# A change to a kernel

A Trainium2 kernel in raw Bass. Each change is traced through the code before it is run; then its result is given, and at the end why.

## The inputs

From the reference program:

~~~python
kernel_name = 'mk_gnn_resnorm_d4_gnn_r8_1ff638'
~~~

The reference program's inputs, by name, type and shape:

~~~text
x: float32 [6250, 256]
src: int32 [100000]
dst: int32 [100000]
L0_gnn_W1: float32 [256, 256]
L0_gnn_att_src1: float32 [4, 64]
L0_gnn_att_dst1: float32 [4, 64]
L0_gnn_b1: float32 [256]
L0_gnn_W2: float32 [256, 64]
L0_gnn_att_src2: float32 [1, 64]
L0_gnn_att_dst2: float32 [1, 64]
L0_gnn_b2: float32 [64]
L0_gnn_Wf: float32 [64, 256]
L0_gnn_bf: float32 [256]
L1_gnn_W1: float32 [256, 128]
L1_gnn_a1: float32 [1, 256]
L1_gnn_W2: float32 [256, 128]
L1_gnn_a2: float32 [1, 256]
L2_gnn_Wq: float32 [256, 256]
L2_gnn_bq: float32 [256]
L2_gnn_Wk: float32 [256, 256]
L2_gnn_bk: float32 [256]
L2_gnn_Wv: float32 [256, 256]
L2_gnn_bv: float32 [256]
L2_gnn_Wo: float32 [256, 256]
L2_gnn_bo: float32 [256]
L3_gnn_W1: float32 [256, 128]
L3_gnn_b1: float32 [128]
L3_gnn_g1: float32 [128]
L3_gnn_be1: float32 [128]
L3_gnn_W2: float32 [128, 64]
L3_gnn_b2: float32 [64]
L3_gnn_g2: float32 [64]
L3_gnn_be2: float32 [64]
L3_gnn_Wfc: float32 [448, 256]
L3_gnn_bfc: float32 [256]
~~~

## The kernel

This version passes the check below. Parts that the changes do not touch are left out, as marked.

~~~python
import concourse.bass as bass
from concourse import mybir
from concourse.alu_op_type import AluOpType as ALU
from contextlib import ExitStack
F32 = mybir.dt.float32
BF16 = mybir.dt.bfloat16
F16 = mybir.dt.float16
I32 = mybir.dt.int32
I16 = mybir.dt.int16
ACT = mybir.ActivationFunctionType
AX = mybir.AxisListType
P = 128
# ... lines 13 to 17 left out
NPAD = NW * P
PAD_ROW = NPAD - 1
GE = P
NSLOT = -(-((E + WIN * (GE - 1)) // GE + 1) // 32) * 32
NBT = NSLOT // 8
# ... lines 23 to 34 left out
def wait(eng, sem, count):
    if isinstance(count, int) and count <= 0:
        return
    eng.wait_ge(sem, count)
class Link:
    def __init__(self, eng, sem):
        self.eng, self.sem, self.n = eng, sem, 0
    def __call__(self, ins):
        self.n += 1
        ins.then_inc(self.sem, 1)
        self.eng.wait_ge(self.sem, self.n)
def apart(eng, sem, count, passed):
    wait(eng, sem, count)
    eng.sem_inc(passed, 1)
def bc(ap, shape):
    return ap.to_broadcast(shape)
class Memory:
# ... lines 52 to 63 left out
    def sem(self, name):
        sem = self.nc.alloc_semaphore(f"{self.stage}_{name}")
# ... lines 66 to 114 left out
def sort_edges(nc, c, name, key_d, other_d, acc, Y, lows, codes, order, tables, scratch, kept, degree, blank, early):
    in_y, in_acc = Region(Y), Region(acc)
    low_t, window_t, code_t, other_t = (in_y.take(RB * P) for _ in range(4))
    place = in_y.take(NSLOT)
# ... lines 119 to 124 left out
    before = in_y.take(P)
    through = in_y.take(P)
    free_y = in_y.used
    with ExitStack() as stack:
# ... lines 129 to 138 left out
        s_empty, s_loaded, s_low, s_code, s_wide, s_step, s_turned, s_copied, s_stored, s_made = (m.sem(x) for x in (
            "empty", "loaded", "low", "code", "wide", "step", "turned", "copied", "stored", "made"))
        with nc.Block() as block:
            @block.sync
            def _(sp):
# ... lines 144 to 149 left out
                if early is not None:
# ... lines 151 to 157 left out
            def _(pool):
# ... lines 159 to 168 left out
                if blank is not None:
# ... lines 170 to 202 left out
    with ExitStack() as stack:
# ... lines 204 to 223 left out
        s_marks, s_counted, s_count, s_sums, s_step, s_ends, s_turned, s_end, s_end1, s_windows = (m.sem(x) for x in (
            "marks", "counted", "count", "sums", "step", "ends", "turned", "end", "end1", "windows"))
        s_hot, s_started, s_starts, s_prefix = (m.sem(x) for x in ("hot", "started", "starts", "prefix"))
        with nc.Block() as block:
            @block.vector
            def _(dve):
                def marks(t, b):
                    wait(dve, s_counted, t - 1)
                    dve.tensor_tensor(window1[b], bc(lane16[:, 0:WIN].rearrange("p (k w) -> p k w", k=1), [P, 8, WIN]),
                                      bc(window_t[:, bass.ds(t * 8, 8)].rearrange("p (k w) -> p k w", w=1), [P, 8, WIN]), ALU.is_equal)
                    for k in range(8):
                        last = dve.tensor_scalar(low1[b][:, k, :], lane16[:, 0:P], low_t[:, bass.ds(t * 8 + k, 1)], None, ALU.is_equal)
# ... lines 236 to 238 left out
                with dve.Fori(1, NB // 2) as i:
# ... lines 240 to 244 left out
                if degree is not None:
# ... lines 246 to 277 left out
                for (a0, a1), ps in zip(cuts(), ps_a):
                    link(dve.scalar_tensor_tensor(place[:, a0:a1], window[:, a0:a1], -float(P), ps[:, 0:a1 - a0], ALU.mult, ALU.add))
                for (a0, a1), ps in zip(cuts(), ps_b):
                    link(dve.tensor_copy(total[:, a0:a1], ps[:, 0:a1 - a0]))
                link(dve.tensor_tensor(place, place, total, ALU.subtract))
                link(dve.tensor_tensor_scan(starts, total, bc(c.zero[:, :], [P, NSLOT]), -1.0, ALU.add, ALU.add))
                link(dve.tensor_tensor(place, place, starts, ALU.add))
            @block.tensor
            def _(pe):
# ... lines 287 to 293 left out
                with pe.Fori(1, NB // 2 - 1) as i:
# ... lines 295 to 318 left out
    with ExitStack() as stack:
# ... lines 320 to 345 left out
        s_step, s_passed = m.sem("step"), m.sem("passed")
        def batches(eng, step):
            step(0, 0)
            step(1, 1)
            with eng.Fori(1, NB // 2 - 1) as i:
                step(i * 2, 0)
                step(i * 2 + 1, 1)
            step(NB - 2, 0)
            step(NB - 1, 1)
        def exists(t):
            return not isinstance(t, int) or t < NB
# ... lines 357 to 361 left out
        with nc.Block() as block:
            @block.sync
            def _(sp):
                def fetch(t, b):
                    if not isinstance(t, int) or t > 1:
                        apart(sp, s_turned, t - 1, s_passed)
                        apart(sp, s_earlier, t * 8 - 8, s_passed)
                    for to, frm in ((low_row[b], lows), (code_row[b], codes)):
                        sp.dma_start(to, frm[bass.ds(t * 8, 8), :].rearrange("k e -> (k e)").rearrange("(a n) -> a n", a=1).to_broadcast([P, 8 * P])).then_inc(s_rows[b], 16)
                batches(sp, fetch)
            @block.vector
            def _(dve):
                def arrived(t, b):
                    dve.wait_ge(s_rows[b], t * 16 + (32 - 16 * b))
                def earlier_in_chunk(t, b):
                    for k in range(8):
                        dve.scalar_tensor_tensor(same[:, k, :], code_row[b][:, k * P:(k + 1) * P], code_t[:, bass.ds(t * 8 + k, 1)], before,
                                                 ALU.is_equal, ALU.mult, accum_out=earlier[b][:, k:k + 1]).then_inc(s_earlier, 1)
                def step(t, b):
                    n = 1 - b
                    now, then = exists(t) and not (isinstance(t, int) and t < 0), exists(t + 1)
# ... lines 383 to 398 left out
                    if then:
                        dve.tensor_tensor(window1[n], bc(lane16[:, 0:WIN].rearrange("p (k w) -> p k w", k=1), [P, 8, WIN]),
                                          bc(window_t[:, bass.ds(u * 8, 8)].rearrange("p (k w) -> p k w", w=1), [P, 8, WIN]), ALU.is_equal)
                    def low_marks(k0, k1):
                        for k in range(k0, k1):
                            last = dve.tensor_scalar(low1[n][:, k, :], lane16[:, 0:P], low_t[:, bass.ds(u * 8 + k, 1)], None, ALU.is_equal)
# ... lines 405 to 427 left out
                    if now:
                        for k in range(8):
# ... lines 430 to 433 left out
                            dve.tensor_scalar(row1[b][:, k, :], lane16[:, 0:P], row[b][:, k:k + 1], other_t[:, bass.ds(t * 8 + k, 1)],
# ... lines 435 to 437 left out
                step(-1, 1)
                batches(dve, step)
# ... lines 440 to 449 left out
                link(dve.scalar_tensor_tensor(order.place[:, :], empty, 1024.0, place, ALU.mult, ALU.add))
                link(dve.tensor_copy(order.window[:, LEAD:LEAD + NSLOT], window))
                link(dve.scalar_tensor_tensor(value, window, 8192.0, order.place[:, :], ALU.mult, ALU.add))
            @block.scalar
            def _(act):
                def step(t, b):
                    act.wait_ge(s_prefix, t + 1)
                    wait(act, s_start, t - 1)
                    act.activation(ahead[b].rearrange("p k w -> p (k w)")[:, WIN:8 * WIN], ps_r[b][:, WIN:8 * WIN], ACT.Copy).then_inc(s_ahead, 1)
                batches(act, step)
            @block.tensor
            def _(pe):
# ... lines 462 to 481 left out
                def put(t, b, k):
                    pe.wait_ge(s_hot, t * 8 + (k + 1))
                    first, final = isinstance(t, int) and t == 0 and k == 0, isinstance(t, int) and t == NB - 1 and k == 7
# ... lines 485 to 487 left out
                def step(t, b):
                    if exists(t + 1):
                        prefix(t + 1, 1 - b)
                    for k in range(5):
                        put(t, b, k)
                    if exists(t + 1):
                        starts(t + 1, 1 - b)
                    for k in range(5, 8):
                        put(t, b, k)
                prefix(0, 0)
                starts(0, 0)
                batches(pe, step)
    with ExitStack() as stack:
# ... lines 501 to 514 left out
        s_id, s_place, s_stored, s_read, s_row, s_equal, s_begins, s_begun, s_flags, s_turns, s_kept, s_step = (m.sem(x) for x in (
            "id", "place", "stored", "read", "row", "equal", "begins", "begun", "flags", "turns", "kept", "step"))
# ... lines 517 to 520 left out
        with nc.Block() as block:
            @block.sync
            def _(sp):
# ... lines 524 to 532 left out
                for q, o in enumerate((P, 2 * P - 1, P - 1)):
                    sp.dma_start(heads[0:NBT, q:q + 1, :].rearrange("t a k -> t (a k)"), scratch[o // P * P:o // P * P + NSLOT * P].rearrange("(t k e) -> t k e", k=8, e=P)[:, :, o % P], allow_slow_non_contiguous=True).then_inc(s_row, 16)
                sp.wait_ge(s_place, 2)
                for d, p, b in by_chunk_d(tables.place, P):
                    sp.dma_start(d, place_t[p, b, :]).then_inc(s_kept, 16)
                for d, t in zip(kept, (order.row[:, 0:NSLOT], order.place[:, :], order.window[:, :])):
                    sp.dma_start(d, t).then_inc(s_kept, 16)
                sp.wait_ge(s_flags, 3)
                for d, p, b in by_chunk_d(tables.flags, 3 * P):
                    sp.dma_start(d, flag[p, b, :, :].rearrange("p b q e -> p b (q e)")).then_inc(s_kept, 16)
                sp.wait_ge(s_turns, 3)
                sp.dma_start(tables.turns, turns[0:NBT, :]).then_inc(s_kept, 16)
                sp.wait_ge(s_kept, 128)
            @block.tensor
            def _(pe):
                for ps, x, s in ((ps_i, value, s_id), (ps_p, order.place[:, :], s_place)):
# ... lines 549 to 558 left out
            def _(dve):
# ... lines 560 to 563 left out
                for k, (to, ps, s) in enumerate(((node_t, ps_i, s_id), (place_t, ps_p, s_place))):
# ... lines 565 to 583 left out
                link(dve.tensor_tensor(links[0:NBT, 0, :], heads[0:NBT, 0, :], heads[0:NBT, 2, :], ALU.is_equal))
                link(dve.tensor_tensor(links[0:NBT, 1, :], heads[0:NBT, 0, :], heads[0:NBT, 1, :], ALU.is_equal))
                for q in range(2):
                    dve.tensor_scalar(turns[0:NBT, 1 + q:17:2], links[0:NBT, q, :], HUGE, -HUGE, ALU.mult, ALU.add).then_inc(s_turns, 1)
                dve.sem_inc(s_turns, 1)
                dve.wait_ge(s_begun, 3)
                if order.begins is not None:
                    dve.tensor_scalar(order.begins[:, 0:512], ps_b[0][:, :], -HUGE, None, ALU.mult)
                    dve.tensor_scalar(order.begins[:, 512:NSLOT], ps_b[1][:, 0:NSLOT - 512], -HUGE, None, ALU.mult)
def linear(nc, c, stage, sources, weights, bias, width, drain_v, drain_a, tables=(), table_by=""):
    with ExitStack() as stack:
# ... lines 595 to 598 left out
        tile = m.sb("tile", [P, 2, max([c0 + n for _, c0, n in tables] + [1])])
# ... lines 600 to 605 left out
        with nc.Block() as block:
            @block.tensor
            def _(pe):
# ... lines 609 to 614 left out
                def product(w, b):
                    pe.wait_ge(s_turned, w + 1)
                    if drain_v is not None:
                        wait(pe, s_v, w - 1)
                    if drain_a is not None:
                        wait(pe, s_a, w - 1)
                    for a0, a1 in cuts:
                        for k, (x, c0, n) in enumerate(sources):
                            last = pe.matmul(ps_o[b][:, a0:a1], turned[0:n, b, k, :], weights[k][0:n, a0:a1],
                                             start=k == 0, stop=k == K - 1 and bias is None)
                        if bias is not None:
# ... lines 626 to 632 left out
                with pe.Fori(1, NW // 2 - 1) as i:
# ... lines 634 to 641 left out
            def _(act):
# ... lines 643 to 648 left out
                def drain(w, b):
                    if drain_a is None:
                        return
                    act.wait_ge(s_product, w + 1)
                    if "a" in table_by:
                        wait(act, s_stored[b], (w // 2) * (16 * len(tables)) if isinstance(w, int) else (w - b) * (8 * len(tables)))
# ... lines 655 to 660 left out
                with act.Fori(1, NW // 2 - 1) as i:
# ... lines 662 to 669 left out
            def _(dve):
                def drain(w, b):
                    if drain_v is None:
                        return
                    dve.wait_ge(s_a if drain_a is not None else s_product, w + 1)
                    if "v" in table_by:
                        wait(dve, s_stored[b], (w // 2) * (16 * len(tables)) if isinstance(w, int) else (w - b) * (8 * len(tables)))
                    drain_v(dve, ps_o[b], w, tile[:, b, :]).then_inc(s_v, 1)
                def fetch(w, b):
                    wait(dve, s_t, w - 1)
                    for k, (x, c0, n) in enumerate(sources):
                        last = dve.tensor_copy(fetched[:, b, k, 0:n], x[:, bass.ds(w, 1), c0:c0 + n].rearrange("p a n -> p (a n)"))
                    last.then_inc(s_fetched, 1)
                fetch(0, 0)
                fetch(1, 1)
                fetch(2, 0)
                drain(0, 0)
                fetch(3, 1)
                drain(1, 1)
                with dve.Fori(1, NW // 2 - 1) as i:
                    fetch(i * 2 + 2, 0)
                    drain(i * 2, 0)
                    fetch(i * 2 + 3, 1)
# ... lines 693 to 695 left out
            if tables:
                @block.sync
                def _(sp):
                    def store(w, b):
                        if "v" in table_by:
                            sp.wait_ge(s_v, w + 1)
                        if "a" in table_by:
                            sp.wait_ge(s_a, w + 1)
                        for table, c0, n in tables:
                            rows = table.rearrange("(w p) n -> w p n", p=P)
                            sp.dma_start(rows[bass.ds(w, 1), :, :].rearrange("w p n -> (w p) n"), tile[:, b, c0:c0 + n]).then_inc(s_stored[b], 16)
                    with sp.Fori(0, NW // 2) as i:
                        store(i * 2, 0)
                        store(i * 2 + 1, 1)
                    for b in range(2):
                        sp.wait_ge(s_stored[b], 16 * len(tables) * (NW // 2))
class Windows:
    def __init__(self, nc, order, engine_type, first, U):
        self.nc, self.order, self.engine_type, self.first, self.U = nc, order, engine_type, first, U
        self.values = None
    def load(self, t0):
        _, self.values = self.nc.values_load_multi_w_load_instructions(
            self.order.window[0:1, bass.ds(t0 * 8 + (self.first + LEAD), self.U * 8)], engines=(self.engine_type,), min_val=0, max_val=NW - 1,
            skip_runtime_bounds_check_because="a window's number is a count of windows, at most WIN")
    def at(self, j, chunk):
        return self.values[j * 8 + chunk - self.first]
def aligned(x, multiple):
    return -(-x // multiple) * multiple
def attention_pass(nc, c, stage, order, tables, table, width, acc, Y, H, C, kind, node=None, value_c0=0, queries=None, early=None):
    guarded, dot, gat = kind in ("gat", "dot"), kind == "dot", kind == "gat"
    CW = C + 2 if gat else C + 1
    R, HC = H * CW, H * C
    RING = 2 if dot else 4
    U = RING
    K9 = 9
    H9 = H * K9
    SEQ = 2 * K9
    ROW = 256
    NODES = 0 if dot else (2 * H if gat else H)
    NARG = 2 if gat else 1
    with ExitStack() as stack:
        m = Memory(nc, stack, stage)
        in_y = Region(Y)
        rows = in_y.take(RING * 8, width).rearrange("p (r k) n -> p r k n", k=8)
        summand = in_y.take(16, R).rearrange("p (b k) n -> p b k n", k=8)
        index = m.sb("index", [P, RING, 8], I32)
        place_row = [m.sb(f"place_row{b}", [P, 8 * P], F16) for b in range(2)]
        turned = [m.sb(f"turned{b}", [P, 8 * P], F32 if dot else BF16) for b in range(2)]
        onehot = [m.sb(f"onehot{b}", [P, 8, P]) for b in range(2)]
        argument = [m.sb(f"argument{b}", [P, NARG, H, 8]) for b in range(2)]
        ps_u = [m.ps(f"ps_u{b}", [P, 512]) for b in range(4)]
        if dot:
            product = [m.sb(f"product{b}", [P, 2, HC]) for b in range(2)]
            ps_q = [m.ps(f"ps_q{b}", [P, 512]) for b in range(2)]
        else:
            spread = [m.sb(f"spread{b}", [P, 8, NODES]) for b in range(2)]
            raw = m.sb("raw", [P, H, 8])
            ps_n = m.ps("ps_n", [P, 512])
        if guarded:
            flags = [m.sb(f"flags{b}", [P, 3 * P], BF16) for b in range(2)]
            turns = [m.sb(f"turns{b}", [1, H * SEQ + 1]) for b in range(2)]
            joined = [m.sb(f"joined{b}", [P, H, K9]) for b in range(2)]
            forward = m.sb("forward", [P, P])
            local = m.sb("local", [P, P])
            widened = m.sb("widened", [P, P])
            peak = m.sb("peak", [P, P])
            row_forward = m.sb("row_forward", [1, H * SEQ])
            row_peak = [m.sb(f"row_peak{b}", [1, H * SEQ + 1]) for b in range(2)]
            fall = m.sb("fall", [1, H])
            fade = [m.sb(f"fade{b}", [P, H]) for b in range(2)]
            ps_l = m.ps("ps_l", [P, 512])
            ps_r = m.ps("ps_r", [P, 512])
        s_rows = [m.sem(f"rows{g}") for g in range(RING * (4 if dot else 1))]
        s_place = [m.sem(f"place{b}") for b in range(2)]
        s_flags = [m.sem(f"flags{b}") for b in range(2)]
        (s_index, s_turned, s_onehot, s_at_node, s_spread, s_raw, s_logit, s_joined, s_product, s_query, s_weight, s_summand, s_summed, s_added,
         s_flat, s_forward, s_local, s_ends, s_row_forward, s_row_peak, s_fall, s_columns, s_fade, s_widened, s_peak, s_back, s_argument, s_own,
         s_faded, s_ready, s_early, s_passed, s_passed_pe, s_passed_sp, s_passed_act) = (m.sem(x) for x in (
            "index", "turned", "onehot", "at_node", "spread", "raw", "logit", "joined", "product", "query", "weight", "summand", "summed", "added",
            "flat", "forward", "local", "ends", "row_forward", "row_peak", "fall", "columns", "fade", "widened", "peak", "back", "argument", "own",
            "faded", "ready", "early", "passed", "passed_pe", "passed_sp", "passed_act"))
        def lives(t):
            return not isinstance(t, int) or 0 <= t < NBT
        def fetched(eng, t, r, pair=None):
            if dot:
                eng.wait_ge(s_rows[r * 4 + pair], t * 16 + (32 - r * 16))
# ... lines 782 to 801 stand in the diff
                n_early = early(sp, s_early) if early is not None else 0
                def fetch(t, j):
# ... lines 804 to 810 stand in the diff
                        for h in range(H):
                            sp.dma_start(flags[b][h * K9:h * K9 + 8, :], tables.flags[bass.ds(t * 8, 8), :]).then_inc(s_flags[b], 16)
# ... lines 813 to 819 stand in the diff
            def _(pool):
                pool.memset(acc[:, 0:NW * R], 0.0).then_inc(s_ready, 1)
                if guarded:
                    for b in range(2):
                        pool.memset(row_peak[b][:, :], -HUGE).then_inc(s_ready, 1)
                        pool.memset(turns[b][:, :], -HUGE).then_inc(s_ready, 1)
                        pool.memset(flags[b][:, :], 0.0).then_inc(s_ready, 1)
                        pool.memset(joined[b][:, :, :], 0.0).then_inc(s_ready, 1)
                def gather(t, j):
                    r = j % RING
                    apart(pool, s_index, t + 1, s_passed)
                    for k in range(8):
                        if k % 2 == 0 and (not isinstance(t, int) or t >= RING):
                            apart(pool, s_summand, t * 4 + (k // 2 + 1 - RING * 4), s_passed)
                        pool.indirect_dma_start(
                            out=rows[:, r, k, :], out_offset=None, in_=table,
                            in_offset=bass.IndirectOffsetOnAxis(ap=index[:, r, k:k + 1], axis=0),
                        ).then_inc(s_rows[r * 4 + k // 2] if dot else s_rows[r], 16)
                batches(pool, gather)
            @block.tensor
            def _(pe):
                windows = None if kind == "neg" and node is None else Windows(nc, order, mybir.EngineType.PE, 4 if dot else 8, U)
                def of_node(t, j):
                    if not lives(t):
                        return
                    pe.wait_ge(s_turned, t + 1)
                    wait(pe, s_spread, t)
                    for k in range(8):
                        last = pe.matmul(ps_n[:, k * 3 * NODES:(k + 1) * 3 * NODES], turned[t % 2 if isinstance(t, int) else j % 2][:, k * P:(k + 1) * P],
                                         node[:, bass.ds(windows.at(windows_j, 8 + k), 1), 0:3 * NODES].rearrange("p a n -> p (a n)"), start=True, stop=True)
                    last.then_inc(s_at_node, 1)
                def query(t, b, pair, chunk):
                    if not lives(t):
                        return
                    pe.wait_ge(s_turned, t + 1)
                    wait(pe, s_product, t * 4 + (pair - 1))
                    for j in range(2):
                        k = pair * 2 + j
                        last = pe.matmul(ps_q[pair % 2][:, j * HC:(j + 1) * HC], turned[b][:, k * P:(k + 1) * P],
                                         queries[:, bass.ds(windows.at(windows_j, chunk + j), 1), :].rearrange("p a n -> p (a n)"), start=True, stop=True)
                    last.then_inc(s_query, 1)
                def sums(t, b, k):
                    if not lives(t):
                        return
                    pe.wait_ge(s_summand, t * 4 + (k // 2 + 1))
                    if k == 0:
                        pe.wait_ge(s_onehot, t + 1)
                    wait(pe, s_added, t * 8 + (k - 3))
                    pe.matmul(ps_u[k % 4][:, 0:R], onehot[b][:, k, :], summand[:, b, k, :], start=True, stop=True).then_inc(s_summed, 1)
                def flat(t, b):
                    if lives(t):
                        apart(pe, s_joined, t + 1, s_passed_pe)
                        if not isinstance(t, int) or t > 0:
                            apart(pe, s_fade, t, s_passed_pe)
                        pe.transpose(ps_l[0:H9, 0:P], joined[b][:, :, :].rearrange("p h k -> p (h k)"), c.ident[:, :]).then_inc(s_flat, 1)
                def ends(t, b):
                    if not lives(t):
                        return
                    apart(pe, s_local, t + 1, s_passed_pe)
                    apart(pe, s_argument, t, s_passed_pe) if not isinstance(t, int) or t > 0 else apart(pe, s_ready, 9, s_passed_pe)
                    for k, e in enumerate((0, P - 1)):
                        pe.matmul(ps_r[0:1, ROW + 1 + k:ROW + 1 + k + H * SEQ:2], local[0:H9, e:e + 1], c.ident[0:H9, 0:H9], start=True, stop=True)
                    pe.matmul(ps_r[0:1, ROW:ROW + H * SEQ:SEQ], c.ones[0:1, 0:1], row_peak[1 - b][:, SEQ - 2:H * SEQ:SEQ], start=True, stop=True).then_inc(s_ends, 1)
                def columns(t, b):
                    if not lives(t):
                        return
                    apart(pe, s_fall, t + 1, s_passed_pe)
                    apart(pe, s_onehot, t + 1, s_passed_pe)
                    for k in range(2):
                        pe.matmul(ps_r[0:H9, 128 + k:129 + k], row_peak[b][:, 1 + k:k + H * SEQ:2], c.ones[0:1, 0:1], start=True, stop=True)
                    pe.matmul(ps_l[:, 256:256 + H], onehot[b][0:1, 0, :], fall[0:1, :], start=True, stop=True).then_inc(s_columns, 1)
                def back(t, b):
                    if not lives(t):
                        return
                    apart(pe, s_peak, t + 1, s_passed_pe)
                    pe.transpose(ps_r[:, 0:H9], peak[0:H9, :], c.ident[0:H9, 0:H9]).then_inc(s_back, 1)
                windows_j = 0
                def step(t, j):
                    nonlocal windows_j
                    windows_j = j
                    b, n = j % 2, 1 - j % 2
                    if not dot:
                        of_node(t + 1, j + 1)
                    sums(t - 1, n, 0)
                    sums(t - 1, n, 1)
                    if dot:
                        query(t, b, 2, 4)
                        query(t, b, 3, 6)
                        sums(t - 1, n, 2)
                        sums(t - 1, n, 3)
                        flat(t, b)
                    elif gat:
                        flat(t, b)
                        sums(t - 1, n, 2)
                        sums(t - 1, n, 3)
                    else:
                        sums(t - 1, n, 2)
                        sums(t - 1, n, 3)
                    if guarded:
                        ends(t, b)
                    sums(t - 1, n, 4)
                    sums(t - 1, n, 5)
                    if guarded:
                        columns(t, b)
                    sums(t - 1, n, 6)
                    if guarded:
                        back(t, b)
                    if dot:
                        query(t + 1, n, 0, 8)
                        query(t + 1, n, 1, 10)
                    sums(t - 1, n, 7)
                windows.load(-1)
                windows_j = 0
                if dot:
# ... lines 934 to 937 left out
                batches(pe, step, NBT + 1, windows)
            @block.scalar
            def _(act):
# ... lines 941 to 951 left out
                def step(t, j):
                    if guarded:
                        fading(t, j % 2)
                    weights(t, j % 2)
                batches(act, step)
            @block.vector
            def _(dve):
                windows = Windows(nc, order, mybir.EngineType.DVE, -12, U)
                def stage_index(t, r):
                    if lives(t):
                        dve.tensor_copy(index[:, r, :], order.row[:, bass.ds(t * 8, 8)]).then_inc(s_index, 1)
                def turn(t, b):
                    if lives(t):
                        dve.wait_ge(s_place[b], t * 8 + (16 - b * 8))
                        wait(dve, s_query if dot else s_at_node, t * 4 - 4 if dot else t - 1)
                        dve.tensor_scalar(turned[b][:, :], place_row[b][:, :], c.lane_p[:, :], None, ALU.is_equal).then_inc(s_turned, 1)
                def mark(t, b):
                    if lives(t):
                        wait(dve, s_summed, t * 8 - 8)
                        dve.tensor_tensor(onehot[b][:, :, :], bc(c.lane[:, :].rearrange("p (k n) -> p k n", k=1), [P, 8, P]),
                                          bc(order.place[:, bass.ds(t * 8, 8)].rearrange("p (k n) -> p k n", n=1), [P, 8, P]), ALU.is_equal).then_inc(s_onehot, 1)
# ... lines 973 to 982 left out
                def add(t, k, chunk, j):
                    if not lives(t):
                        return
                    mine = acc[:, bass.ds(windows.at(j, chunk) * R, R)]
# ... lines 987 to 992 left out
                def fade_first(t, b, chunk, j):
                    if not lives(t):
                        return
                    part = acc[:, bass.ds(windows.at(j, chunk) * R, R)].rearrange("p (h n) -> p h n", h=H)
# ... lines 997 to 1003 left out
                def meet(t, b, r):
                    if lives(t):
# ... lines 1006 to 1008 left out
                        if gat:
                            dve.tensor_tensor(argument[b][:, 1, :, :], spread[b][:, :, H:2 * H].rearrange("p k h -> p h k"),
                                              bc(order.begins[:, bass.ds(t * 8, 8)].rearrange("p (h k) -> p h k", h=1), [P, H, 8]), ALU.add).then_inc(s_own, 1)
# ... lines 1012 to 1061 left out
                def subtract(t, b):
# ... lines 1063 to 1066 left out
                    if dot:
                        dve.tensor_tensor(argument[b][:, 0, :, :], joined[b][:, :, 0:8], highest, ALU.subtract).then_inc(s_argument, 1)
                    else:
                        dve.wait_ge(s_own, t + 1)
                        dve.tensor_tensor(argument[b][:, :, :, :], argument[b][:, :, :, :], bc(highest.rearrange("p (a h) k -> p a h k", a=1), [P, 2, H, 8]), ALU.subtract).then_inc(s_argument, 1)
                def step(t, j):
                    b, n, r = j % 2, 1 - j % 2, j % RING
                    rp = (j - 1) % RING
                    if dot:
                        multiply(t, b, r, 0)
                        add(t - 2, 4, -12, j)
                        reduce(t, b, 0)
                        add(t - 2, 5, -11, j)
                        multiply(t, b, r, 1)
                        weigh(t - 1, n, rp, 0)
                        reduce(t, b, 1)
                        multiply(t, b, r, 2)
                        add(t - 2, 6, -10, j)
                        reduce(t, b, 2)
                        add(t - 2, 7, -9, j)
                        multiply(t, b, r, 3)
                        weigh(t - 1, n, rp, 1)
                        reduce(t, b, 3)
                        turn(t + 1, n)
                    else:
                        sum_parts(t, b)
                        weigh(t - 1, n, rp, 0)
                        add(t - 2, 4, -12, j)
                        meet(t, b, r)
                        add(t - 2, 5, -11, j)
                        weigh(t - 1, n, rp, 1)
                        leak(t, b)
                        add(t - 2, 6, -10, j)
                        if gat:
                            join(t, b)
                        add(t - 2, 7, -9, j)
                    mark(t, b)
                    weigh(t - 1, n, rp, 2)
                    if guarded:
                        scan_forward(t, b)
                        fade_first(t - 1, n, -8, j)
                        scan_back(t, b)
                    add(t - 1, 0, -8, j)
                    if guarded:
                        row_scan_forward(t, b)
                    weigh(t - 1, n, rp, 3)
                    if guarded:
                        row_scan_back(t, b)
                    add(t - 1, 1, -7, j)
                    if guarded:
                        drop(t, b)
                    add(t - 1, 2, -6, j)
                    if guarded:
                        widen(t, b)
                    add(t - 1, 3, -5, j)
                    if guarded:
                        top(t, b)
                    if not dot:
                        turn(t + 2, b)
                    if lives(t):
                        stage_index(t + RING, r)
                    if guarded:
                        subtract(t, b)
                for t in range(RING):
                    stage_index(t, t)
                dve.wait_ge(s_ready, 9 if guarded else 1)
                turn(0, 0)
                if not dot:
                    turn(1, 1)
                batches(dve, step, NBT + 2, windows)
def sum_pass(nc, c, stage, order, table, width, acc):
    RING = 4
    with ExitStack() as stack:
        m = Memory(nc, stack, stage)
        rows = m.sb("rows", [P, RING, 8, width])
        index = m.sb("index", [P, RING, 8], I32)
        onehot = [m.sb(f"onehot{b}", [P, 8, P]) for b in range(2)]
        ps_u = [m.ps(f"ps_u{b}", [P, 512]) for b in range(8)]
        s_rows = [[m.sem(f"rows{r}_{h}") for h in range(2)] for r in range(RING)]
        s_index, s_onehot, s_summed, s_added, s_passed = (m.sem(x) for x in ("index", "onehot", "summed", "added", "passed"))
# ... lines 1147 to 1164 stand in the diff
                def gather(t, r):
                    apart(pool, s_index, t + 1, s_passed)
                    for k in range(8):
                        if k % 4 == 0 and (not isinstance(t, int) or t >= RING):
                            apart(pool, s_summed, t * 8 + (k + 4 - RING * 8), s_passed)
                        pool.indirect_dma_start(
                            out=rows[:, r, k, :], out_offset=None, in_=table,
                            in_offset=bass.IndirectOffsetOnAxis(ap=index[:, r, k:k + 1], axis=0),
                        ).then_inc(s_rows[r][k // 4], 16)
                batches(pool, gather)
            @block.tensor
            def _(pe):
                def step(t, r):
                    b = r % 2
                    pe.wait_ge(s_onehot, t + 1)
                    for k in range(8):
                        if k % 4 == 0:
                            pe.wait_ge(s_rows[r][k // 4], t * 16 + (64 - r * 16))
                        wait(pe, s_added, t * 8 + (k - 7))
                        pe.matmul(ps_u[k][:, 0:width], onehot[b][:, k, :], rows[:, r, k, :], start=True, stop=True).then_inc(s_summed, 1)
                batches(pe, step)
            @block.vector
            def _(dve):
                windows = Windows(nc, order, mybir.EngineType.DVE, -8, RING)
                def mark(t, b):
                    if lives(t):
                        wait(dve, s_summed, t * 8 - 8)
                        dve.tensor_tensor(onehot[b][:, :, :], bc(c.lane[:, :].rearrange("p (k n) -> p k n", k=1), [P, 8, P]),
                                          bc(order.place[:, bass.ds(t * 8, 8)].rearrange("p (k n) -> p k n", n=1), [P, 8, P]), ALU.is_equal).then_inc(s_onehot, 1)
                def stage_index(t, r):
                    if lives(t):
                        dve.tensor_copy(index[:, r, :], order.row[:, bass.ds(t * 8, 8)]).then_inc(s_index, 1)
                def step(t, r):
                    mark(t, r % 2)
                    for k in range(8):
                        if lives(t - 1):
                            mine = acc[:, bass.ds(windows.at(r, k - 8) * width, width)]
                            dve.wait_ge(s_summed, t * 8 + (k - 7))
                            wait(dve, s_added, t * 8 + (k - 8))
                            dve.tensor_tensor(mine, mine, ps_u[k][:, 0:width], ALU.add).then_inc(s_added, 1)
                    if lives(t - 1):
                        stage_index(t + (RING - 1), (r - 1) % RING)
                for t in range(RING):
                    stage_index(t, t)
                batches(dve, step, NBT + 1, windows)
def all_windows(x, n=D):
    return x[:, 0:NW * n].rearrange("p (w n) -> p w n", n=n)
def keep_valid(link, dve, c, x):
    n = x.shape[2]
    link(dve.tensor_tensor(x[:, LAST:NW, :], x[:, LAST:NW, :], bc(c.valid[:, :].rearrange("p (w n) -> p w n", n=1), [P, 2, n]), ALU.mult))
def normalize(link, dve, c, x, scratch, small):
    mean, var = small[:, 0, :], small[:, 1, :]
    def wide(a):
        return bc(a.rearrange("p (w n) -> p w n", n=1), [P, NW, D])
    link(dve.tensor_reduce(mean, x, AX.X, ALU.add))
    link(dve.tensor_scalar(mean, mean, 1.0 / D, None, ALU.mult))
    halves = (slice(0, NW // 2), slice(NW // 2, NW))
    for half in halves:
        part = x[:, half, :]
        link.to_square(dve.tensor_tensor(part, part, bc(mean[:, half].rearrange("p (w n) -> p w n", n=1), [P, NW // 2, D]), ALU.subtract))
    for k, half in enumerate(halves):
        link.squared(k)
        link(dve.tensor_reduce(var[:, half], scratch[:, half, :], AX.X, ALU.add))
    link.asked(dve.tensor_scalar(var, var, 1.0 / D, EPS, ALU.mult, ALU.add))
    link(dve.tensor_tensor(x, x, wide(var), ALU.mult))
    keep_valid(link, dve, c, x)
def inverse_root(pool, minus_half, x):
    return pool.tensor_tensor(x, x, bc(minus_half, [P, x.shape[1]]), ALU.pow)
def on_vector(nc, c, stage, loads, work, root=None, squares=None, behind=()):
    with ExitStack() as stack:
        m = Memory(nc, stack, stage)
        s_loaded, s_step, s_ask, s_root = (m.sem(x) for x in ("loaded", "step", "ask", "root"))
        s_centred, s_squared, s_behind = m.sem("centred"), m.sem("squared"), m.sem("behind")
        with nc.Block() as block:
            if squares is not None:
                @block.scalar
                def _(act):
                    to, frm = squares
                    n = NW * D // 2
                    for k in range(2):
                        act.wait_ge(s_centred, k + 1)
                        act.activation(to[:, k * n:(k + 1) * n], frm[:, k * n:(k + 1) * n], ACT.Square).then_inc(s_squared, 1)
            if root is not None:
# ... lines 1248 to 1273 left out
def spread_row(v, n):
    return row(v).to_broadcast([P, n]) if len(v.shape) == 1 else v.to_broadcast([P, n])
# ... lines 1276 to 1284 left out
def gnn_kernel(nc, x, src, dst,
# ... lines 1286 to 1289 left out
    tables = {n: nc.dram_tensor(f"table_{n}", [NPAD, n], F32, kind="Internal").ap() for n in (264, 66, 258, 256, 512, 128, 64)}
    with ExitStack() as stack:
# ... lines 1292 to 1296 left out
        order.place = m.sb("place", [P, NSLOT])
        order.window = m.sb("window", [P, WT], I32)
        order.begins = m.sb("begins", [P, NSLOT])
        kept = {n: (nc.dram_tensor(f"kept_row_{n}", [P, NSLOT], I32, kind="Internal").ap(),
                    nc.dram_tensor(f"kept_place_{n}", [P, NSLOT], F32, kind="Internal").ap(),
                    nc.dram_tensor(f"kept_window_{n}", [P, WT], I32, kind="Internal").ap()) for n in ("dst", "src")}
        def move_order(name, load):
            s_moved = m.sem(f"moved_{name}_{load}")
            with nc.Block() as block:
                @block.sync
                def _(sp):
                    for d, t in zip(kept[name], (order.row[:, 0:NSLOT], order.place[:, :], order.window[:, :])):
                        to, frm = (t, d) if load else (d, t)
# ... lines 1310 to 1322 left out
        for n in ("dst", "src"):
            edges[n] = Keep()
            edges[n].place = nc.dram_tensor(f"places_{n}", [NSLOT, P], F16, kind="Internal").ap()
            edges[n].flags = nc.dram_tensor(f"flags_{n}", [NSLOT, 3 * P], BF16, kind="Internal").ap()
            edges[n].turns = nc.dram_tensor(f"turns_{n}", [NBT, 18], F32, kind="Internal").ap()
# ... lines 1328 to 1349 left out
        def at(t, w, n, c0=0, c1=None):
            return t[:, bass.ds(w * n + c0, (n if c1 is None else c1) - c0)]
        with ExitStack() as st:
# ... lines 1353 to 1364 left out
            def drain_v(dve, ps, w, tile):
                dve.tensor_copy(at(X, w, D), ps[:, 0:256])
                return dve.tensor_copy(nodes[:, bass.ds(w, 1), :].rearrange("p a n -> p (a n)"), ps[:, 256:264])
            def drain_a(act, ps, w, tile):
                return act.activation(tile[:, 0:264], ps[:, 0:264], ACT.Copy)
            linear(nc, c, "a1l", [(x3, 0, P), (x3, P, P)], [W[:, 0, :], W[:, 1, :]], None, 264, drain_v, drain_a, [(tables[264], 0, 264)], "a")
# ... lines 1371 to 1393 left out
        attention_pass(nc, c, "a1e", order, edges["dst"], tables[264], 264, acc, Y, 4, 64, "gat", node=node_parts)
        with ExitStack() as st:
# ... lines 1396 to 1413 left out
            def drain_v2(dve, ps, w, tile):
                dve.tensor_copy(acc[:, bass.ds(w * 64 + NW * 66, 64)], ps[:, 0:64])
                return dve.tensor_copy(nodes[:, bass.ds(w, 1), 0:2].rearrange("p a n -> p (a n)"), ps[:, 64:66])
            def drain_a2(act, ps, w, tile):
                return act.activation(tile[:, 0:66], ps[:, 0:66], ACT.Copy)
            linear(nc, c, "a2l", [(y3, 0, P), (y3, P, P)], [W[:, 0, :], W[:, 1, :]], None, 66, drain_v2, drain_a2, [(tables[66], 0, 66)], "a")
        on_vector(nc, c, "a2s", [], with_own(1))
        attention_pass(nc, c, "a2e", order, edges["dst"], tables[66], 66, acc, Y, 1, 64, "gat", node=node_parts, early=load_x)
# ... lines 1422 to 1435 left out
        with ExitStack() as st:
# ... lines 1437 to 1450 left out
            def drain_vb(dve, ps, w, tile):
                return dve.tensor_copy(nodes[:, bass.ds(w, 1), 0:2].rearrange("p a n -> p (a n)"), ps[:, 258:260])
            def drain_ab(act, ps, w, tile):
                return act.activation(tile[:, 0:258], ps[:, 0:258], ACT.Copy)
            linear(nc, c, "bl", [(x3, 0, P), (x3, P, P)], [W[:, 0, :], W[:, 1, :]], None, 260, drain_vb, drain_ab, [(tables[258], 0, 258)], "a")
        on_vector(nc, c, "bs", [], lambda link, dve: split_nodes(link, dve, nodes[:, :, 0:2], 2))
        move_order("src", True)
        attention_pass(nc, c, "be", order, edges["src"], tables[258], 258, acc, Y, 2, 128, "neg", node=node_parts)
        with ExitStack() as st:
# ... lines 1460 to 1498 left out
            linear(nc, c, "tl", [(x3, 0, P), (x3, P, P)], [W[:, 0, :], W[:, 1, :]], None, 768, drain_vt, None, [(tables[512], 0, 512)], "v")
        R = 8 * 33
        attention_pass(nc, c, "te", order, edges["src"], tables[512], 512, acc, Y, 8, 32, "dot", value_c0=256, queries=x3)
# ... lines 1502 to 1520 left out
        def convolve(tag, sources, weights, n):
            def drain_v(dve, ps, w, tile):
                dve.tensor_tensor(tile[:, 0:n], ps[:, 0:n], bc(small[:, 1, bass.ds(w, 1)], [P, n]), ALU.mult)
                return dve.tensor_tensor(at(acc, w, n), ps[:, 0:n], bc(small[:, 1, bass.ds(w, 1)], [P, n]), ALU.mult)
            linear(nc, c, tag + "l", sources, weights, None, n, drain_v, None, [(tables[n], 0, n)], "v")
            sum_pass(nc, c, tag + "e", order, tables[n], n, acc)
        def batch_norm(tag, n, to, b, gamma, beta):
            with ExitStack() as st:
# ... lines 1529 to 1534 left out
                s_loaded, s_step, s_part, s_sum, s_ask, s_root = (mm.sem(x) for x in ("loaded", "step", "part", "sum", "ask", "root"))
# ... lines 1536 to 1628 left out
~~~

## The check

Each version is built for the chip and then run in the instruction-level simulator with its race detector on. The run must end, and the outputs must be finite and agree with the reference within bounds. A version can fail by a data race, a semaphore race, a deadlock, NaN or inf, wrong values, a read of memory that it has not written, or a refusal by the build. The simulator fills memory that was never written with NaN and refuses most reads of bytes that still belong to an earlier tile.

## Change 1, to the kernel above

~~~diff
--- before.py
+++ after.py
@@ -782,20 +782,10 @@
             else:
                 eng.wait_ge(s_rows[r], t * 32 + (128 - r * 32))
         def batches(eng, step, last=NBT, windows=None):
-            if windows is not None:
-                windows.load(0)
-            for j in range(U):
-                step(j, j)
-            with eng.Fori(1, NBT // U) as i:
-                if windows is not None:
-                    windows.load(i * U)
-                for j in range(U):
-                    step(i * U + j, j)
-            if last > NBT:
-                if windows is not None:
-                    windows.load(NBT)
-                for t in range(NBT, last):
-                    step(t, t - NBT)
+            for t in range(last):
+                if windows is not None and t % U == 0:
+                    windows.load(t)
+                step(t, t % U)
         with nc.Block() as block:
             @block.sync
             def _(sp):
@@ -804,7 +794,7 @@
                     b = j % 2
                     if not isinstance(t, int) or t > 1:
                         apart(sp, s_turned, t - 1, s_passed_sp)
-                    sp.dma_start(place_row[b][:, :], tables.place[bass.ds((t if not isinstance(t, int) else min(t, NBT - 1)) * 8, 8), :].rearrange("k e -> (k e)").rearrange("(a n) -> a n", a=1).to_broadcast([P, 8 * P])).then_inc(s_place[b], 16)
+                    sp.dma_start(place_row[b][:, :], tables.place[bass.ds(t * 8, 8), :].rearrange("k e -> (k e)").rearrange("(a n) -> a n", a=1).to_broadcast([P, 8 * P])).then_inc(s_place[b], 16)
                     if guarded and lives(t):
                         if not isinstance(t, int) or t > 1:
                             apart(sp, s_peak, t - 1, s_passed_sp)
@@ -813,7 +803,7 @@
                         sp.dma_start(turns[b][0:1, 0:H * SEQ].rearrange("p (h j) -> p h j", j=SEQ),
                                      bc(tables.turns[bass.ds(t, 1), :].rearrange("p (h j) -> p h j", h=1), [1, H, SEQ])).then_inc(s_flags[b], 16)
                 sp.wait_ge(s_ready, 9 if guarded else 1)
-                batches(sp, fetch, NBT + 1 if dot else NBT + 2)
+                batches(sp, fetch)
                 if n_early:
                     sp.wait_ge(s_early, 16 * n_early)
             @block.gpsimd
@@ -1147,18 +1137,10 @@
         def lives(t):
             return not isinstance(t, int) or 0 <= t < NBT
         def batches(eng, step, last=NBT, windows=None):
-            if windows is not None:
-                windows.load(0)
-            for j in range(RING):
-                step(j, j)
-            with eng.Fori(1, NBT // RING) as i:
-                if windows is not None:
-                    windows.load(i * RING)
-                for j in range(RING):
-                    step(i * RING + j, j)
-            if last > NBT:
-                windows.load(NBT)
-                step(NBT, 0)
+            for t in range(last):
+                if windows is not None and t % RING == 0:
+                    windows.load(t)
+                step(t, t % RING)
         with nc.Block() as block:
             @block.gpsimd
             def _(pool):
~~~

### Trace

1. Hunks in order.
   - Hunk 1, attention `batches`: the peeled U steps, the `eng.Fori` loop and the tail become one Python loop over `range(last)`. It touches every step function on SP, Pool, PE, ACT and DVE, and the `windows.load` calls.
   - Hunk 2, attention `fetch`: the `min(t, NBT - 1)` clamp on the `tables.place` row goes. It touches `place_row[b]` and `s_place[b]`.
   - Hunk 3: SP runs `batches(sp, fetch)`, so NBT trips instead of NBT+1 or NBT+2.
   - Hunk 4, `sum_pass` `batches`: the same unrolling with RING = 4. It touches `rows`, `index`, `onehot`, the eight `ps_u` banks and their semaphores.

2. Does the new loop visit the same (t, j) pairs? `NSLOT = ... // 32 * 32` makes NSLOT a multiple of 32, and `NBT = NSLOT // 8` makes NBT a multiple of 4. U is 4, or 2 for dot. The old order was t = 0..U-1 with j = t, then i*U+j for i from 1 to NBT/U-1, then NBT with j = 0 and NBT+1 with j = 1. The new j = t % U gives t = 0→0, t = 5→1 (U = 4), NBT→0 and NBT+1→1. The pairs are identical. The old sum pass tail was step(NBT, 0), and NBT % 4 = 0 gives the same.

3. Are windows loaded at the same points? The old loads stood at 0, at i*U and at NBT when last > NBT. The new ones stand at each t % U == 0, including t = NBT where last exceeds NBT. PE's `windows.load(-1)` stays ahead of them. For DVE attention, first is -12 and `at(j, chunk)` indexes j*8+chunk+12: chunk -12 with j = 0 gives 0, chunk -5 with j = 3 gives 31, inside 32 values. On PE with first 8, j = 3 and chunk 15 also give 31. For dot on PE, first is 4 and j = 1, chunk 11 gives 15 of 16. No index leaves its list. The slice starts t0*8+first+LEAD are those that the loop computed, now constants, and the printed 0, -1 and NBT were already constants.

4. The important difference is `lives`: `not isinstance(t, int) or 0 <= t < NBT`. Inside Fori every t, including t+1, t+2 and t+RING, counted as live, so the final trips ran extra work. Now those stop at NBT. Each extra increment may have had a waiter, so they are taken one by one.

5. `turn`. For non-dot, `turn(0, 0)` and `turn(1, 1)` are followed by `turn(t + 2, b)`. At t = NBT-3 it runs turn(NBT-1); at t = NBT-2 and later it runs nothing. `s_turned` ends at NBT. Its waiters are `of_node(t)`, needing t+1 with t < NBT, hence at most NBT; `query`, the same bound; and `fetch(t)`, needing t-1, at most NBT-2. All are reached. For dot, `turn(t + 1, n)` stops at NBT-1 likewise.

6. Does `turn` still get its place rows? It waits `s_place[b]` for t*8 + (16 - b*8). t = 0: 16. t = 1, b = 1: 16. t = 2: 32. t = NBT-1 (odd, b = 1): (NBT-1)*8+8 = 8*NBT. Fetches with b = 1 number NBT/2, each adding 16, hence 8*NBT. For t = NBT-2, b = 0: 8*NBT-16+16 = 8*NBT, also equal. The shortened SP loop delivers exactly enough. No place DMA is left without a waiter, either.

7. Is the clamp's removal an out-of-bounds read? The largest t in `fetch` is NBT-1, so rows (NBT-1)*8 .. NBT*8-1 = NSLOT-1 of a [NSLOT, P] table are read. It is in bounds. `tables.turns` has NBT rows and t stays below it.

8. Buffer reuse on `place_row[b]`: fetch(2) needs `s_turned` ≥ 1, meaning turn(0) has completed reading slot 0; fetch(t) needs t-1, so turn(t-2) is done. The integer test `t > 1` skips only 0 and 1, which have no earlier owner. For `flags[b]` and `turns[b]`, the `s_peak` wait is t-1 under the same test, and `sp.wait_ge(s_ready, 9 ...)` orders the memsets before the first.

9. `stage_index`. It seeds t = 0..RING-1 and then `stage_index(t + RING, r)` under `lives(t)`. `s_index` ends at NBT. Pool's `gather(t)` needs t+1, at most NBT. The Pool `s_summand` wait applies for t >= RING: with U = 4, t = 4 and k = 0 it is 16+1-16 = 1, and for t = NBT-1, k = 6 it is 4(NBT-1)+4-16, below the 4*NBT that live weighs would supply. In dot, RING = 2 makes t = 2, k = 0 need 8+1-8 = 1. The formulas are unchanged and the guard now covers integers properly.

10. `of_node(t + 1)` on PE: calls run up to NBT-1, so `s_at_node` ends at NBT. The printed waiter is turn's t-1, at most NBT-2. Its `wait(pe, s_spread, t)` needs at most NBT-1. The producer `sum_parts` is left out, but it is called for steps with live t. The first call, in the left-out lines after `windows.load(-1)`, is not altered.

11. `query` in dot: pairs 0 and 1 of batch t+1, pairs 2 and 3 of batch t. At t = NBT-1 the pairs 2 and 3 run, and pair 0 of NBT does not. `s_query` is 4*NBT; turn(t) waits 4t-4, at most 4*NBT-8. `wait(pe, s_product, t*4 + (pair-1))` peaks at 4*NBT-2. Would an unlive `multiply` fall short? Its body is left out, but no batch-NBT product is needed by a printed wait.

12. `sums(t - 1)` at t = 0 returns, since -1 is not live; at t = NBT it serves batch NBT-1, needing `s_summand` up to 4*NBT and `s_onehot` NBT. `weigh(t - 1)` runs through step NBT on DVE and `mark` through NBT-1. `wait(pe, s_added, t*8 + (k-3))` peaks at 8*NBT-4; add(t-2) and add(t-1) cover all through step NBT+1. The PSUM slot k % 4 is thus protected as before. `flat`, `ends`, `columns` and `back` are all live-guarded with integers; `ends` uses `s_ready` only for t = 0 and `s_argument` ≥ t otherwise, so t = 1 waits 1.

13. Row waits: `s_rows[r]` for t*32 + (128 - r*32). t = 5, r = 1: 160+96 = 256, the second eight increments of 16. Correct. Dot: t = 3, r = 1: 48+16 = 64, second pair of gathers on that semaphore.

14. `sum_pass`: `stage_index(t + 3, (r - 1) % 4)` for lives(t-1). t = 1 stages 4 in slot 0; t = NBT-4 stages NBT-1; total NBT. Step NBT adds batch NBT-1 waiting `s_summed` ≥ 8*NBT+k-7, reaching 8*NBT at k = 7. PE `s_rows[r][k // 4]`: t = 4, r = 0 gives 128, two rounds of 4*16. The PE wait on `s_added` is t*8+k-7, at most 8*NBT-8. Every count closes.

15. Capacity. The unrolled program calls `values_load_multi_w_load_instructions` once per U batches, each for up to 32 values. `self.values` is replaced each time, so older values die; the passing code already made several such loads per engine in each of several passes. How the builder assigns registers, and whether code length matters, the Trainium skill does not say. The executed work is practically that of the loop.

16. Left-out lines (the bodies of `add`, `weigh`, `scan_*` and ACT's `weights`) could treat an integer t specially. The printed ones test only for t below a small bound, and old dot code already ran integers 0, 1, NBT and NBT+1. No printed line discriminates in the middle.

17. Weighing: no fault was found. The riskiest effect is the lost batches past NBT and the shortened SP loop; it closes by the `s_place` count 8*NBT against `dve.wait_ge(s_place[b], t * 8 + (16 - b * 8))`. What remains is build-side risk from the unrolled length and unseen bodies. The forecast is that the version passes.

Verdict before the run: it passes the check (chance of passing: 86 in 100).

### Result

The version passed the check. It also gave the right result on a Trainium2 chip.

## Why change 1 passed

A near version failed with a semaphore race:

~~~text
SemaphoreRace: Pool (I-36535) clears semaphore 107:a1e_place0 from 848 to 0 but is not ordered after these increments of it, which may then land after it:
  SP (I-5827) (incremented it to 848)
~~~

From that version to this one:

~~~diff
--- before.py
+++ after.py
@@ -795,5 +795,5 @@
                     if not isinstance(t, int) or t > 1:
                         apart(sp, s_turned, t - 1, s_passed_sp)
-                    sp.dma_start(place_row[b][:, :], tables.place[bass.ds((t if not isinstance(t, int) else min(t, NBT - 1)) * 8, 8), :].rearrange("k e -> (k e)").rearrange("(a n) -> a n", a=1).to_broadcast([P, 8 * P])).then_inc(s_place[b], 16)
+                    sp.dma_start(place_row[b][:, :], tables.place[bass.ds(t * 8, 8), :].rearrange("k e -> (k e)").rearrange("(a n) -> a n", a=1).to_broadcast([P, 8 * P])).then_inc(s_place[b], 16)
                     if guarded and lives(t):
                         if not isinstance(t, int) or t > 1:
@@ -804,5 +804,5 @@
                                      bc(tables.turns[bass.ds(t, 1), :].rearrange("p (h j) -> p h j", h=1), [1, H, SEQ])).then_inc(s_flags[b], 16)
                 sp.wait_ge(s_ready, 9 if guarded else 1)
-                batches(sp, fetch, NBT + 1 if dot else NBT + 2)
+                batches(sp, fetch)
                 if n_early:
                     sp.wait_ge(s_early, 16 * n_early)
~~~

The likeliest break was a fetch left without a waiter.

In the passing kernel `lives(t)` was true for every loop value. The last `Fori` trips therefore ran `turn(NBT, 0)` and, outside dot, `turn(NBT + 1, 1)`. Each waited on `s_place[b]`, and the extra, clamped fetches existed to feed them.

With integer `t`, `lives` allows only `0 <= t < NBT`, so these turns vanish.

The near version kept `batches(sp, fetch, NBT + 1 if dot else NBT + 2)`. Its message shows `a1e_place0` at 848 = 53 × 16, so slot 0 was fetched for t = 0, 2, ..., 104, and NBT is 104. The last wait on that slot is `turn(102, 0)`: 102*8 + 16 = 832. Nothing waits for the 53rd increment, made by SP (I-5827), before Pool clears the semaphore. In the passing kernel `turn(104, 0)` waited for 104*8 + 16 = 848.

`batches(sp, fetch)` stops at t = 103. Slot 0 ends at 832 and slot 1 at 103*8 + 8 = 832, each matched by its last wait. The clamp then has nothing to clamp.

The rule comes from the message: a clear must be ordered after every earlier increment of the semaphore.

The trace in hindsight. The forecast was right. Step 6 decided it: it matched the last wait on each slot to 8*NBT and stated that "No place DMA is left without a waiter". Steps 4 and 5 had found why the extra turns disappear.

Step 16 is false where it says the printed lines "test only for t below a small bound": `lives` also tests `0 <= t < NBT`, as step 4 itself quotes.

Steps 10, 11, 15 and 16 leaned in part on left-out bodies or on the builder. The pass settles that the unrolled length builds and that those bodies accept integer `t` here. The chip result was also right.

To carry over. When a runtime loop is unrolled into Python integers, recheck every guard such as `lives` that now prunes the last trips, and confirm that each SP DMA's final increment still has a wait before the semaphore is cleared.
